# A change to a kernel

A Trainium2 kernel in raw Bass. Each change is traced through the code before it is run; then its result is given, and at the end why.

## The inputs

The reference program's inputs, by name, type and shape:

~~~text
x: float32 [128, 64, 128]
ctx_1024: float32 [128, 64, 128]
mask_BxSxS2_bf1: bool [128, 64, 64]
g_xattn: float32 [4]
g_ffn: float32 [4]
L0_xattn_Wq: float32 [128, 1024]
L0_xattn_Wk: float32 [128, 1024]
L0_xattn_Wv: float32 [128, 1024]
L0_xattn_Wo: float32 [1024, 128]
L0_ffn_W_sw: float32 [128, 8]
L0_ffn_b_sw: float32 [8]
L0_ffn_W1: float32 [8, 128, 512]
L0_ffn_b1: float32 [8, 512]
L0_ffn_W2: float32 [8, 512, 128]
L0_ffn_b2: float32 [8, 128]
L1_xattn_wq: float32 [128, 128]
L1_xattn_bq: float32 [128]
L1_xattn_wk: float32 [128, 128]
L1_xattn_bk: float32 [128]
L1_xattn_wv: float32 [128, 128]
L1_xattn_bv: float32 [128]
L1_xattn_wo: float32 [128, 128]
L1_xattn_bo: float32 [128]
L1_ffn_w1: float32 [512, 128]
L1_ffn_b1: float32 [512]
L1_ffn_w2: float32 [128, 512]
L1_ffn_b2: float32 [128]
L2_xattn_Wq: float32 [128, 128]
L2_xattn_bq: float32 [128]
L2_xattn_Wk: float32 [128, 128]
L2_xattn_bk: float32 [128]
L2_xattn_Wv: float32 [128, 128]
L2_xattn_bv: float32 [128]
L2_xattn_Wo: float32 [128, 128]
L2_xattn_bo: float32 [128]
L2_ffn_router_kernel_DE: float32 [128, 8]
L2_ffn_kernel_gating_EDF: float32 [8, 128, 256]
L2_ffn_kernel_up_EDF: float32 [8, 128, 256]
L2_ffn_kernel_down_EFD: float32 [8, 256, 128]
L3_xattn_Wq: float32 [128, 128]
L3_xattn_bq: float32 [128]
L3_xattn_Wk: float32 [128, 128]
L3_xattn_bk: float32 [128]
L3_xattn_Wv: float32 [128, 128]
L3_xattn_bv: float32 [128]
L3_xattn_Wo: float32 [128, 128]
L3_xattn_bo: float32 [128]
L3_ffn_Wg: float32 [128, 8]
L3_ffn_W1: float32 [8, 128, 512]
L3_ffn_b1: float32 [8, 512]
L3_ffn_W2: float32 [8, 512, 128]
L3_ffn_b2: float32 [8, 128]
~~~

## The kernel

This version passes the check below. Parts that the changes do not touch are left out, as marked.

~~~python
from contextlib import ExitStack
import numpy as np
import concourse.bass as bass
from concourse import mybir
P = 128
ALU = mybir.AluOpType
ACT = mybir.ActivationFunctionType
F32 = mybir.dt.float32
BF16 = mybir.dt.bfloat16
U8 = mybir.dt.uint8
I32 = mybir.dt.int32
U32 = mybir.dt.uint32
AX = mybir.AxisListType
BATCH, SEQ, D = 128, 64, 128
TOKENS = BATCH * SEQ
TILES = TOKENS // P
# ... lines 17 to 19 left out
FF = 512
FF2 = 256
SLOTS = 512
# ... lines 23 to 31 left out
C_IDENT, C_TRI, C_ONES, C_JMASK, C_ECOL, C_BLK, C_ITEM = 0, 128, 256, 384, 388, 396, 412
C_AMASK = C_ITEM + TOP2_TILES
C_TOKEN = C_AMASK + 8
C_COLS = C_TOKEN + TILES
R_X, R_XN, R_TOKEN, R_FIRST, R_LOGITS = 0, D, 2 * D, 2 * D + 1, 2 * D + 4
ROW = R_LOGITS + EXPERTS
# ... lines 38 to 54 left out
        self.eng, self.items, self.t, self.i, self.unroll, self.depth = eng, items, t, i, unroll, depth
        self.counts = {}
    def live(self, s):
        return self.i is not None or 0 <= self.t - s < self.items
    def par(self, s, buffers=2):
        return (self.t - s) % buffers
    def item(self, s):
        return self.t - s if self.i is None else self.i * self.unroll + (self.t - s)
    def done(self, s):
        if self.i is None:
            return max(0, min(self.t - s + 1, self.items))
        if s not in self.counts:
            self.counts[s] = self.eng.to_reg(self.i * self.unroll + (self.t - s + 1))
        return self.counts[s]
# ... lines 69 to 80 left out
def pipeline(eng, items, depth, emit, unroll=2):
    for t in range(items + depth - 1):
        emit(Step(eng, items, t))
def wait(eng, sem, count):
    if not (isinstance(count, int) and count <= 0):
        eng.wait_ge(sem, count)
class Phase:
# ... lines 88 to 94 stand in the diff
    def sb(self, name, shape, dt=F32):
        return self.ctx.enter_context(self.nc.sbuf_tensor(f"{self.name}_{name}", shape, dt))
    def ps(self, name, shape, dt=F32):
        return self.ctx.enter_context(self.nc.psum_tensor(f"{self.name}_{name}", shape, dt))
    def sem(self, name):
        self.held.append(self.nc.alloc_semaphore(f"{self.name}_{name}"))
        return self.held[-1]
    def sems(self, names):
        return [self.sem(n) for n in names.split()]
def load_inputs(nc, g, t):
    with ExitStack() as ctx:
# ... lines 106 to 112 stand in the diff
            sp.dma_start(gates_raw[:, 4:8], t["g_ffn"].partition_broadcast(P)).then_inc(gates_in, 16)
            sp.dma_start(g.const[:, :], t["consts"]).then_inc(loaded, 16)
# ... lines 115 to 128 left out
class Head:
    def __init__(self, ph, g, rows):
        self.g, self.rows = g, rows
        self.got = ph.sb("got", [P, 2, 2, 2, D])
        self.term = ph.sb("term", [P, 2, 2, D])
        self.arrived = [ph.sem(f"arrived{k}") for k in range(2)]
        self.terms_done, self.partly, self.combined = ph.sems("terms_done partly combined")
    def load(self, sp, t, s):
        for k in range(2):
            if t.live(s):
                wait(sp, self.terms_done, t.done(s + 2))
                first = k * TOKENS + t.item(s) * 2 * P
                sp.dma_start(self.got[:, t.par(s), k, :, :], self.rows[first:first + 2 * P].rearrange("(t p) d -> p t d", p=P)).then_inc(
                    self.arrived[t.par(s)], 16)
    def combine(self, nc, pool, t, s, ready, count):
        g, par, n = self.g, t.par(s), t.done(s)
        tiles = slice(t.item(s) * 2, t.item(s) * 2 + 2)
        xs = g.x[:, tiles, :]
        pool.wait_ge(ready, count)
        wait(pool, self.arrived[par], t.landed(s, 2))
        wait(pool, self.combined, t.done(s + 1))
        for k in range(2):
            last = nc.gpsimd.tensor_tensor(self.term[:, k, :, :], self.got[:, par, k, :, :], g.weight[k][:, tiles].unsqueeze(2).broadcast_to([P, 2, D]),
                                           ALU.mult)
        last.then_inc(self.terms_done, 1)
        pool.wait_ge(ready, count)
        wait(pool, self.terms_done, n)
        nc.gpsimd.tensor_tensor(self.term[:, 0, :, :], self.term[:, 0, :, :], self.term[:, 1, :, :], ALU.add).then_inc(self.partly, 1)
        pool.wait_ge(ready, count)
        wait(pool, self.partly, n)
        nc.gpsimd.tensor_tensor(xs, xs, self.term[:, 0, :, :], ALU.add).then_inc(self.combined, 1)
class Weigh:
    def __init__(self, ph, g, gate_col, tot=None):
        self.g, self.gate_col, self.tot = g, gate_col, tot
# ... lines 163 to 184 left out
        T, E, V = TILES, EXPERTS, nc.vector
# ... lines 186 to 188 left out
        done = [0]
# ... lines 190 to 255 left out
class Router:
    def __init__(self, ph, g, w, bias, kind, slots, tiles):
        self.g, self.w, self.bias, self.kind, self.slots, self.tiles = g, w, bias, kind, slots, tiles
# ... lines 259 to 270 left out
        self.chosen, self.before, self.of_batch = ph.sb("chosen", wide, BF16), ph.sb("before", [P, EXPERTS], BF16), ph.sb("of_batch", [P, EXPERTS])
        self.counts, self.ranked = ph.sb("counts", wide), ph.sb("ranked", wide)
        self.expert_base = ph.sb("expert_base", narrow)
        self.rank, self.slot, self.lost = (ph.sb(n, narrow) for n in ("rank", "slot", "lost"))
        (self.w_in, self.part, self.stats, self.eps, self.rstd_done, self.xn_done,
         self.chosen_done, self.put_done, self.chained, self.totalled) = ph.sems(
            "router_w_in tail_part tail_stats tail_eps tail_rstd_done tail_xn_done "
            "chosen_done put_done chained totalled")
# ... lines 279 to 285 stand in the diff
            sp.dma_start(self.bias_s[:, :], self.bias.partition_broadcast(P)).then_inc(self.w_in, 16)
    def prepare(self, nc, dve):
        g = self.g
        nc.vector.memset(self.chosen[:, :, :], 0.0)
        nc.vector.memset(self.before[:, :], 0.0)
        nc.vector.tensor_scalar(self.rev[:, :], g.const[:, C_ECOL:C_ECOL + EXPERTS], -1.0, float(EXPERTS), ALU.mult, ALU.add)
        nc.vector.tensor_scalar(self.base[:, :], g.const[:, C_ECOL:C_ECOL + EXPERTS], float(REGION), -1.0,
                                ALU.mult, ALU.add).then_inc(self.chained, 1)
        dve.wait_ge(self.chained, 1)
    def batch(self, t, s):
        return t.live(s) and (t.t - s) % self.nb == self.nb - 1
    def depth(self):
        return 5 + self.nb
# ... lines 299 to 358 left out
    def dve(self, nc, dve, t, s, updated, n_updated, read, n_read):
        g, k, V = self.g, self.tiles, nc.vector
# ... lines 361 to 425 left out
        if t.live(s + 1):
            wait(dve, self.rstd_done, n1)
            for tile in range(k):
                last = V.tensor_scalar(
                    g.xn[:, t.item(s + 1) * k + tile, :], g.x[:, t.item(s + 1) * k + tile, :],
                    self.mv[:, t.par(s + 1), tile, 0:1], self.rstd[:, t.par(s + 1), tile:tile + 1], ALU.subtract, ALU.mult)
            last.then_inc(self.xn_done, 1)
    def chain(self, count, name):
# ... lines 434 to 443 stand in the diff
def attention_split(nc, g, name, gate_col, wq, bq, wk, bk, wv, bv, wo, bo, kind, mask=None, head=None, stream=None, router=None, weights=None, out=None):
    ITEMS = TILES // 2
    SCALE = float(1.0 / np.sqrt(np.float32(8)))
    HIDE = float(2.0 ** 100)
    folded, stable = kind == "masked", kind == "stable"
    STAT, NORM, TURN, PROJ = 1, 2, 3, 4
    SCORE, PROB, OUT, STREAM = (5, 6, 7, 8) if stable else (5, 7, 8, 9)
    SLOTS_QK, SLOTS_CTX = 4, 8
    LAST = STREAM + 1
    with ExitStack() as ctx:
        ph = Phase(nc, ctx, name)
        head = head and Head(ph, g, head)
        tail = router and Router(ph, g, *router, 2)
        weigh = weights and Weigh(ph, g, weights)
        wq_s, wk_s, wv_s = ph.sb("wq", [P, D]), ph.sb("wk", [P, D]), ph.sb("wv", [P, D])
        wo_s = ph.sb("wo", [P, 2, D]) if folded else ph.sb("wo", [P, D])
        bq_s, bk_s, bq_scaled = ph.sb("bq", [P, 1]), ph.sb("bk", [P, 1]), ph.sb("bq_scaled", [P, 1])
        bk_masked = ph.sb("bk_masked", [P, 4])
        bv_s, bv_three, bo_s = ph.sb("bv", [P, 1]), ph.sb("bv_three", [P, 3]), ph.sb("bo", [1, D])
        bias, bias_rest = ph.sb("bias", [3, 2, D]), ph.sb("bias_rest", [3, 2, D])
        bias_part, bias_rows = ph.sb("bias_part", [3, 3, 2, D], BF16), ph.sb("bias_rows", [3, 2, D], BF16)
        minus_ones = ph.sb("minus_ones", [P, 64], BF16)
        ctx_t = ph.sb("ctx_t", [P, SLOTS_CTX, 256])
# ... lines 467 to 469 left out
        q_t, k_t = ph.sb("q_t", [P, SLOTS_QK, 256]), ph.sb("k_t", [P, SLOTS_QK, 256])
        q_m = ph.sb("q_m", [P, SLOTS_QK, 4, 256])
        k_m = None if stable else ph.sb("k_m", [P, SLOTS_QK, 4, 256])
        val = ph.sb("val", [P, 2, 2, 16, 2, 9])
# ... lines 474 to 477 left out
            split, top_d = ph.sb("split", [P, 4, 4, 8], BF16), ph.sb("top_d", [P, 2, 8, P], BF16)
# ... lines 479 to 481 left out
            mask_raw = ph.sb("mask_raw", [P, 2, TILES, 64], U8)
            hide = ph.sb("hide", [P, 2, TILES, 64], BF16)
        X, Z = ph.ps("X", [P, 4, 512]), ph.ps("Z", [P, 4, 512])
# ... lines 485 to 490 left out
        (weights_in, cleared, widened, bias_filled, bias_copied, bias_chained, ready, hidden, stats_part, stats_done, eps_done, rstd_done, xn_done, xv_filled, xv_drained, qk_filled, q_ready, qk_drained,
         scored, s_filled, top_done, hi_done, rest_done, mid_done, split_done, top_filled, diag_done, p_filled, relu_done, plus_done, log_done, prob_done, joined,
         o_filled, recip_done, o_drained, turned_filled, turned_drained, wo_filled, wo_drained, ranks_filled, ranks_drained) = ph.sems(
            "weights_in cleared widened bias_filled bias_copied bias_chained ready hidden stats_part stats_done eps_done rstd_done xn_done xv_filled xv_drained qk_filled q_ready qk_drained "
            "scored s_filled top_done hi_done rest_done mid_done split_done top_filled diag_done p_filled relu_done plus_done log_done prob_done joined "
            "o_filled recip_done o_drained turned_filled turned_drained wo_filled wo_drained ranks_filled ranks_drained")
        ctx_in = [ph.sem(f"ctx_in{k}") for k in range(SLOTS_CTX)]
# ... lines 498 to 504 stand in the diff
        T0 = STREAM
        DEPTH = LAST + 5 if tail else LAST
        XV_BEATS, TURNED_FROM = ITEMS + PROB - TURN, T0 + 2 if folded else OUT
        TURNED_BEATS = (ITEMS + (T0 + 2 if tail else OUT)) - TURNED_FROM
        RANKS_BEATS = ITEMS + 1
        def turns(t):
            return (not folded and t.live(OUT)) or (tail and t.live(T0 + 2))
        def ranks(t):
            return tail and (t.live(T0 + 3) or tail.batch(t, T0 + 4))
        def reused(t, s, slots):
# ... lines 515 to 520 stand in the diff
            sp.dma_start(bq_s[:, :], bq).then_inc(weights_in, 16)
            sp.dma_start(bk_s[:, :], bk).then_inc(weights_in, 16)
            if folded:
                sp.dma_start(bias[:, 0, :], bv.partition_broadcast(3)).then_inc(weights_in, 16)
                sp.dma_start(bias[:, 1, :], bo.partition_broadcast(3)).then_inc(weights_in, 16)
                for h in range(2):
                    sp.dma_start(wo_s[64 * h:64 * h + 64, :, :], wo).then_inc(weights_in, 16)
                for h in range(2):
                    sp.dma_start(mask_raw[:, h, :, :], mask[h]).then_inc(weights_in, 16)
            else:
                sp.dma_start(bv_s[:, :], bv.unsqueeze(1)).then_inc(weights_in, 16)
                sp.dma_start(bo_s[:, :], bo.unsqueeze(0)).then_inc(weights_in, 16)
# ... lines 533 to 560 stand in the diff
            if out is not None:
# ... lines 562 to 571 stand in the diff
                    tail.scatter(nc, pool, t, T0)
                if t.live(NORM):
                    wait(pool, stats_done, t.done(NORM))
                    nc.gpsimd.tensor_tensor(var_eps[:, t.par(NORM), :], mv[:, t.par(NORM), :, 1], g.eps[:, 0:2], ALU.add).then_inc(eps_done, 1)
                if tail:
                    tail.add_eps(nc, pool, t, T0 + 1)
                if t.live(NORM):
                    wait(pool, eps_done, t.done(NORM))
                    nc.gpsimd.tensor_tensor(rstd[:, t.par(NORM), :], var_eps[:, t.par(NORM), :], g.neg_half[:, 0:2],
                                            ALU.pow).then_inc(rstd_done, 1)
                if tail:
                    tail.root(nc, pool, t, T0 + 1)
                if head and t.live(1):
                    head.combine(nc, pool, t, 1, ready, 1)
# ... lines 586 to 634 stand in the diff
                    xs = g.x[:, t.item(STREAM) * 2:t.item(STREAM) * 2 + 2, :]
                    V.scalar_tensor_tensor(xs, WO, g.gate[:, gate_col:gate_col + 1], xs,
                                           ALU.mult, ALU.add).then_inc(wo_drained, 1)
# ... lines 638 to 658 left out
            def step(t):
# ... lines 660 to 701 left out
                if t.live(PROB) and stable:
                    wait(dve, plus_done, 4 * t.done(PROB))
                    wait(dve, prob_done, t.done(PROB))
                    V.tensor_tensor(soft[:, t.par(PROB), :, :], soft[:, t.par(PROB), :, :], prob_t[:, t.par(PROB), :, :], ALU.add).then_inc(joined, 1)
                if t.live(NORM):
                    normalise(t)
                if not folded:
# ... lines 709 to 716 stand in the diff
        @block.scalar
        def _(act):
            if stable:
                nc.scalar.preload_act_table_set("natural_log_exp_and_others")
            def step(t):
# ... lines 722 to 757 left out
                if turns(t):
                    wait(act, turned_filled, beats(t.t, TURNED_FROM, TURNED_BEATS))
                    if not folded and t.live(OUT):
                        last = nc.scalar.copy(ctx_out_t[:, t.par(OUT), :, :, :].rearrange("p t b q -> p b t q"),
                                              TURNED[:, 0:256].rearrange("p (b t q) -> p b t q", b=2, t=2))
# ... lines 763 to 780 stand in the diff
            def bank_read(t, r):
                if stable:
                    wait(pe, plus_done, 4 * t.done(PROB) - 3 + r)
                else:
                    wait(pe, prob_done, 4 * t.done(PROB) - 3 + r)
            def step(t):
                wait(pe, xv_drained, beats(t.t - 1, TURN, XV_BEATS))
                wait(pe, o_drained, t.done(OUT + 1))
                if t.live(PROB):
                    slot = t.par(PROB, SLOTS_QK)
# ... lines 791 to 909 left out
            def stream_out(t):
                if t.live(STREAM):
# ... lines 912 to 917 left out
                    if folded:
                        for tile in range(2):
                            nc.tensor.matmul(WO[:, tile, :], ones_bf, bias_rows[:, 1, :], start=True, stop=False)
                        for c in range(2):
                            for b in range(2):
                                for tile in range(2):
                                    rows = slice(64 * tile, 64 * tile + 64)
                                    last = nc.tensor.matmul(WO[64 * b:64 * b + 64, tile, :], ctx_out[rows, t.par(STREAM), b, c:P:2],
                                                            wo_s[rows, c, :], start=False, stop=c == 1)
                    else:
                        nc.tensor.matmul(WO, ones_bf, bias_rows[:, 1, :].unsqueeze(1).broadcast_to([3, 2, D]), start=True, stop=False)
                        for tile in range(2):
# ... lines 930 to 937 stand in the diff
def attention_wide(nc, g, t_in, router, dropped, later):
    ITEMS, DEPTH = TILES, 8
    SCALE = 1.0 / 8.0
    with ExitStack() as ctx:
        ph = Phase(nc, ctx, "l0")
        tail = Router(ph, g, *router, 1)
        wq_s, wk_s = ph.sb("wq", [P, 8, P]), ph.sb("wk", [P, 8, P])
        wv_s, wo_s = ph.sb("wv", [P, 2, 512]), ph.sb("wo", [P, 2, 8, D])
        ctx_t = ph.sb("ctx_t", [P, 4, P])
# ... lines 947 to 949 left out
        q_t, k_t = ph.sb("q_t", [P, 2, 8, P]), ph.sb("k_t", [P, 2, 8, P])
        val = ph.sb("val", [P, 2, 2, 8, 64])
# ... lines 952 to 961 left out
        weights_in, ready, emptied, filled_first, filled_later, mix_done = ph.sems("weights_in ready emptied filled_first filled_later mix_done")
        mix_stored = [ph.sem(f"mix_stored{k}") for k in range(2)]
        UNROLL = tail.nb
        tail.slots_clear = (filled_first, 16 * FILLS)
        ctx_in = [ph.sem(f"ctx_in{k}") for k in range(4)]
# ... lines 967 to 970 left out
        NAMES = "k0 k1 q0 q1 pt0 pt1 v0 v1".split()
        BANK = dict(k0=0, k1=1, q0=2, q1=3, pt0=0, pt1=1, v0=2, v1=0)
        MISC = R[:, 3, :]
# ... lines 974 to 980 stand in the diff
            return t.eng.to_reg(t.i * 32 + 16 * ((t.t - s) // 4 + 1))
        @block.sync
        def _(sp):
            wo_v = t_in["L0_wo"].rearrange("(c p) d -> p c d", p=P)
            sp.dma_start(wq_s[:, :, :], t_in["L0_wq"].rearrange("d (c n) -> d c n", c=8)).then_inc(weights_in, 16)
# ... lines 986 to 992 left out
            def step(t):
                if t.live(2):
                    wait(sp, filled["v1"], t.done(6))
                    sp.dma_start(ctx_t[:, t.par(2, 4), :], g.ctx_t[:, bass.ds(t.item(2) * P, P)]).then_inc(ctx_in[t.par(2, 4)], 16)
                if t.t < FILLS:
                    sp.dma_start(slots_v[0][t.t], empty[:, :, 0:slots_v[0].shape[3]]).then_inc(filled_first, 16)
                elif t.t < 2 * FILLS:
                    sp.dma_start(slots_v[1][t.t - FILLS], empty[:, :, :]).then_inc(filled_later, 16)
                if t.live(11):
                    wait(sp, mix_done, t.done(11))
                    sp.dma_start(dropped[t.item(11) * P:t.item(11) * P + P], mixed[:, t.par(11), :]).then_inc(mix_stored[t.par(11)], 16)
# ... lines 1004 to 1008 left out
        def _(pool):
            def step(t):
                n0, n5 = t.done(0), t.done(5)
                if t.live(5):
                    wait(pool, recip_done, n5)
                    nc.gpsimd.tensor_tensor(prob[:, t.par(5, 4), :, :, :], prob[:, t.par(5, 4), :, :, :],
                                            recip[:, t.par(5), :, :].unsqueeze(3).broadcast_to([P, 8, 2, 64]), ALU.mult).then_inc(scaled, 1)
                if t.live(0):
                    wait(pool, stats_done, n0)
                    nc.gpsimd.tensor_tensor(var_eps[:, t.par(0):t.par(0) + 1], mv[:, t.par(0), 1:2], g.eps[:, 0:1],
                                            ALU.add).then_inc(eps_done, 1)
                    wait(pool, eps_done, n0)
                    nc.gpsimd.tensor_tensor(rstd[:, t.par(0):t.par(0) + 1], var_eps[:, t.par(0):t.par(0) + 1],
                                            g.neg_half[:, 0:1], ALU.pow).then_inc(rstd_done, 1)
# ... lines 1023 to 1030 stand in the diff
        def _(dve):
            nc.vector.memset(empty[:, :, :], 0.0).then_inc(emptied, 1)
            dve.wait_ge(emptied, 1)
            nc.vector.memset(empty[:, :, R_TOKEN:R_TOKEN + 1], NOWHERE).then_inc(emptied, 1)
            dve.wait_ge(weights_in, 96)
            nc.vector.tensor_copy(top[:, 0, 0:2], g.const[:, 0:2]).then_inc(ready, 1)
            tail.prepare(nc, dve)
            def step(t):
# ... lines 1039 to 1094 left out
            def step(t):
                n3, n4, n5, n6 = (t.done(s) for s in range(3, 7))
                def copy_out(name, count, out, scale=1.0):
                    wait(act, filled[name], count)
                    nc.scalar.activation(out, R[:, BANK[name], :].rearrange("p (c n) -> p c n", c=out.shape[1]), ACT.Copy,
                                         scale=scale).then_inc(drained[name], 1)
                if t.live(3):
                    copy_out("k0", n3, k_t[:, t.par(3), 0:4, :])
                    copy_out("q0", n3, q_t[:, t.par(3), 0:4, :], SCALE)
                    copy_out("q1", n3, q_t[:, t.par(3), 4:8, :], SCALE)
                if t.live(6):
                    copy_out("pt0", n6, prob_t[:, 0:4, :])
                    copy_out("pt1", n6, prob_t[:, 4:8, :])
                if t.live(5):
                    copy_out("v0", n5, val[:, t.par(5), 0, :, :])
                    copy_out("v1", n5, val[:, t.par(5), 1, :, :])
                if t.live(6):
                    wait(act, o_filled, n6)
                    for b in range(2):
                        rows = slice(64 * b, 64 * b + 64)
                        last = nc.scalar.copy(out_t[rows, t.par(6), :, b, :], O[rows, 0, :, :])
                    last.then_inc(o0_drained, 1)
                if t.live(4):
                    flat = prob[:, t.par(4, 4), :, :, :].rearrange("p h a k -> p (h a k)")
                    wait(act, s_drained, n4)
                    nc.scalar.activation(flat, flat, ACT.Exp).then_inc(prob_ready, 1)
# ... lines 1121 to 1123 left out
        def _(pe):
            def step(t):
# ... lines 1126 to 1185 left out
                if t.live(2) or t.live(7) or t.live(10) or t.live(11) or ranks_next:
# ... lines 1187 to 1205 left out
                    if ranks_next:
                        wait(pe, tail.chosen_done, t.batches(12, tail.nb))
                        last = tail.count(nc, pe, t, 8, MISC[:, 3 * P + 8:3 * P + 72])
# ... lines 1209 to 1215 stand in the diff
    FC = 2 if dynamic else 4
    C = ERF_C if kind == "gelu" else 1.0
# ... lines 1218 to 1223 stand in the diff
        b1_s, b1_scaled, b2_s = ph.sb("b1", [P, 2, 4]), ph.sb("b1_scaled", [P, 2, 4]), ph.sb("b2", [P, 2, D])
        hid = ph.sb("hid", [P, 2, FC, SLOTS])
        act_gate = ph.sb("act_gate", [P, FC, SLOTS])
# ... lines 1227 to 1230 left out
        X, Y, H = ph.ps("X", [P, 512]), ph.ps("Y", [P, 512]), ph.ps("H", [P, 4, 512])
# ... lines 1232 to 1235 left out
        h_filled = [ph.sem(f"h_filled{c}") for c in range(4)]
        h_drained = [ph.sem(f"h_drained{c}") for c in range(4)]
# ... lines 1238 to 1244 stand in the diff
        def x_landed(t, s):
            return 16 * ((t.t - s) // XS + 1) if t.t >= s else 0
        @block.sync
        def _(sp):
            def step(t):
# ... lines 1250 to 1286 left out
        def _(pool):
            def step(t):
                if t.live(4):
                    for k in range(SUB):
                        if k == 0:
                            wait(pool, y_drained, t.done(4))
# ... lines 1293 to 1298 stand in the diff
                pool.wait_ge(stored[k], 16 * SUB * ITEMS // 2)
        @block.vector
        def _(dve):
            V = nc.vector
            V.tensor_scalar(gate_c[:, :], gate, 1.0 / C, None, ALU.mult)
            V.memset(act_gate[:, :, :], 0.0).then_inc(go, 1)
            def step(t):
                n1, n2, n3 = t.done(1), t.done(2), t.done(3)
                bias_landed = t.landed(2, 2)
# ... lines 1308 to 1313 stand in the diff
                    wait(dve, summed, n3)
# ... lines 1315 to 1349 left out
                if t.live(3):
# ... lines 1351 to 1354 left out
                    else:
                        wait(dve, based, n3)
                        for k in range(SUB):
                            last = V.scalar_tensor_tensor(y[:, t.par(3), k, :], Y[:, P * k:P * k + P],
# ... lines 1359 to 1370 stand in the diff
        def _(act):
            def step(t):
                n2, n3 = t.done(2), t.done(3)
                if t.live(2):
                    if gated:
                        wait(act, shifted, n2)
                        nc.scalar.activation(soft[:, t.par(2, XS), :, :], soft[:, t.par(2, XS), :, :], ACT.Exp).then_inc(soft_ready, 1)
                    for c in range(FC):
                        wait(act, h_filled[c], n2)
                        if dynamic:
                            wait(act, h_drained[c + 2], n3)
                            nc.scalar.activation(act_gate[:, c, :], H[:, c, :], ACT.Silu).then_inc(gate_ready[c], 1)
                        else:
                            wait(act, b1_ready, n2)
                            nc.scalar.activation(hid[:, t.par(2), c, :], H[:, c, :], ACT.Gelu if kind == "gelu" else ACT.Relu,
                                                 bias=b1_scaled[:, t.par(2), c:c + 1], scale=C).then_inc(h_drained[c], 1)
# ... lines 1387 to 1424 left out
def bitlinear_ffn(nc, g, t_in):
    ITEMS, DEPTH, RING = TILES // 2, 12, 8
    gate_col = 5
    with ExitStack() as ctx:
        ph = Phase(nc, ctx, "bit")
        w_raw = [ph.sb("w1_raw", [P, FF]), ph.sb("w2_raw", [P, FF])]
        w_q = [ph.sb("w1_q", [P, FF], BF16), ph.sb("w2_q", [P, FF], BF16)]
        b1_s, b2_s = ph.sb("b1", [P, FF]), ph.sb("b2", [P, D])
# ... lines 1433 to 1436 left out
        xn, hid = ph.sb("xn", [P, 4, 2, D]), ph.sb("hid", [P, 4, 2, FF])
# ... lines 1438 to 1441 left out
        mult, deq = ph.sb("mult", [P, RING, 4]), ph.sb("deq", [P, RING, 4])
# ... lines 1443 to 1446 left out
        XT, H = ph.ps("XT", [P, 512]), ph.ps("H", [P, 2, FF])
        HT, Y, W = ph.ps("HT", [P, 8, P]), ph.ps("Y", [P, 512]), ph.ps("W", [P, 512])
        (weights_in, chained, w_summed, w_totalled, ready, stats_part, stats_done, xn_done, x_big, h_big, squared, means, widened,
         rooted, unit_part, unit_done, inverted, mult_done, scaled, x_rounded, xt_filled, xt_drained, h_filled, h_read,
         hid_done, h_ssq, h_rounded, ht_filled, ht_drained, y_filled, y_read, y_added) = ph.sems(
# ... lines 1452 to 1458 stand in the diff
            return max(0, min(t, ROOTS))
# ... lines 1460 to 1469 left out
        def _(pool):
            G_ = nc.gpsimd
            def step(t):
# ... lines 1473 to 1489 left out
                if t.t >= 3:
# ... lines 1491 to 1494 left out
                    G_.tensor_tensor(unit[:, :], big[:, t.t % 4, :], root[:, slot, 2:6], ALU.mult).then_inc(unit_part, 1)
# ... lines 1496 to 1498 left out
                    G_.tensor_tensor(inv[:, :], unit[:, :], neg_one[:, :], ALU.pow).then_inc(inverted, 1)
# ... lines 1500 to 1505 stand in the diff
        @block.vector
# ... lines 1507 to 1626 left out
            def step(t):
                if t.live(6):
                    wait(pe, xt_drained, t.done(6))
                    wait(pe, h_read, t.done(7))
                    for k in range(2):
                        last = nc.tensor.matmul(H[:, k, :], xq_t[:, t.par(6), k, :], w_q[0][:, :], start=True, stop=True)
                    last.then_inc(h_filled, 1)
                if t.live(5):
                    wait(pe, x_rounded, t.done(5))
                    for k in range(2):
                        last = nc.tensor.transpose(XT[:, P * k:P * k + P], x_round[:, t.par(5), k, :], ident)
                    last.then_inc(xt_filled, 1)
                if t.live(10):
                    wait(pe, h_rounded, t.done(10))
                    wait(pe, ht_drained, t.done(11))
                    for k in range(8):
                        last = nc.tensor.transpose(HT[:, k, :], h_round[:, t.par(10), k // 4, P * (k % 4):P * (k % 4) + P], ident)
                    last.then_inc(ht_filled, 1)
                if t.live(11):
                    if not t.live(10):
                        wait(pe, ht_drained, t.done(11))
                    if not t.live(6):
                        wait(pe, y_read, t.done(12))
                    for k in range(8):
                        last = nc.tensor.matmul(Y[:, P * (k // 4):P * (k // 4) + P], hq_t[:, t.par(11), k, :],
                                                w_q[1][:, P * (k % 4):P * (k % 4) + P], start=k % 4 == 0, stop=k % 4 == 3)
                    last.then_inc(y_filled, 1)
# ... lines 1654 to 1657 left out
def build(nc, t, out):
    with ExitStack() as ctx:
# ... lines 1660 to 1662 left out
        g.const = ctx.enter_context(nc.sbuf_tensor("const_table", [P, C_COLS], F32))
# ... lines 1664 to 1667 left out
        g.ctx_t = t["ctx_t"]
# ... lines 1669 to 1678 left out
        slots0, slots3 = dram("slots0", TOKENS, R_LOGITS), dram("slots3", TOKENS, ROW)
        g.slots = dram("slots2", EXPERTS * REGION, R_LOGITS - R_XN)
# ... lines 1681 to 1686 left out
        attention_split(nc, g, "l2", 2, t["L2_wq"], t["L2_bq"], t["L2_wk"], t["L2_bk"], t["L2_wv"], t["L2_bv"],
                         t["L2_wo"], t["L2_bo"], "masked", t["mask"], router=(t["F2_wg"], None, "top2", g.slots), weights=6)
# ... lines 1689 to 1695 stand in the diff
    m = a["mask_BxSxS2_bf1"].view(np.uint8)
# ... lines 1697 to 1738 left out
~~~

## The check

Each version is built for the chip and then run in the instruction-level simulator with its race detector on. The run must end, and the outputs must be finite and agree with the reference within bounds. A version can fail by a data race, a semaphore race, a deadlock, NaN or inf, wrong values, a read of memory that it has not written, or a refusal by the build. The simulator fills memory that was never written with NaN and refuses most reads of bytes that still belong to an earlier tile.

## Change 1, to the kernel above

~~~diff
--- before.py
+++ after.py
@@ -88,7 +88,11 @@
     def __init__(self, nc, ctx, name):
         self.nc, self.ctx, self.name = nc, ctx, name
         self.held = []
-        ctx.callback(self.clear)
+        self.old, Phase.left = Phase.left, self.held
+    left = []
+    def clear_old(self):
+        if self.old:
+            self.nc.clear_and_free_semaphores(self.old)
     def clear(self):
         self.nc.clear_and_free_semaphores(self.held)
         self.nc.all_engine_barrier()
@@ -106,7 +110,7 @@
         ph = Phase(nc, ctx, "setup")
         gates_raw = ph.sb("gates_raw", [P, 8])
         loaded, tanh_done, gates_in = ph.sems("loaded tanh_done gates_in")
-        block = ctx.enter_context(nc.Block())
+        block = ctx.enter_context(nc.Block(no_gpsimd_drain=True))
         @block.sync
         def _(sp):
             sp.dma_start(gates_raw[:, 0:4], t["g_xattn"].partition_broadcast(P)).then_inc(gates_in, 16)
@@ -279,7 +283,8 @@
         self.sent = [ph.sem(f"sent{k}") for k in range(2)]
         self.slots_clear = None
         self.loads = 16 * (1 + (bias is not None))
-        self.ph, self.steps = ph, {}
+        links = {"first": (5, 6), "top2": (5, 12), "gated": (5, 5)}[kind]
+        self.steps = {(name, k): ph.sem(f"{name}{k}") for name, most in zip(("slots", "choice"), links) for k in range(1, most + 1)}
     def load(self, sp):
         sp.dma_start(self.w_s[:, :], self.w).then_inc(self.w_in, 16)
         if self.bias is not None:
@@ -434,10 +439,7 @@
         at = [0]
         def link():
             at[0] += 1
-            key = (name, at[0])
-            if key not in self.steps:
-                self.steps[key] = self.ph.sem(f"{name}{at[0]}")
-            return self.steps[key], count
+            return self.steps[name, at[0]], count
         return link
 def beats(t, first, n):
     return max(0, min(t - first + 1, n))
@@ -498,7 +500,7 @@
         q_masked = [ph.sem(f"q_masked{k}") for k in range(SLOTS_QK)]
         x_in = [ph.sem(f"x_in{k}") for k in range(8)] if stream is not None else None
         x_stored = ph.sem("x_stored")
-        block = ctx.enter_context(nc.Block())
+        block = ctx.enter_context(nc.Block(no_gpsimd_drain=True))
         ident = g.const[:, C_IDENT:C_IDENT + P]
         ones_bf = g.const_bf[0:3, C_ONES:C_ONES + P]
         LOADED = 16 * (8 + 3 * folded)
@@ -515,6 +517,29 @@
             return 16 * ((t.t - s) // slots + 1) if t.t >= s else 0
         @block.sync
         def _(sp):
+            def tokens(a, s, t):
+                return a[t.item(s) * 2 * P:t.item(s) * 2 * P + 2 * P].rearrange("(t p) d -> p t d", p=P)
+            def step(t):
+                if t.live(0) and x_in:
+                    sp.dma_start(g.x[:, t.item(0) * 2:t.item(0) * 2 + 2, :], tokens(stream, 0, t)).then_inc(x_in[t.par(0, 8)], 16)
+                if t.live(0) and head:
+                    head.load(sp, t, 0)
+                if t.live(2):
+                    wait(sp, xv_filled, beats(t.t - 10 + PROB, TURN, XV_BEATS) if t.t >= 10 else 0)
+                    slot = t.par(2, SLOTS_CTX)
+                    sp.dma_start(ctx_t[:, slot, :], g.ctx_t[:, t.item(2) * 256:t.item(2) * 256 + 256]).then_inc(ctx_in[slot], 16)
+                if t.live(PROJ):
+                    slot, before = t.par(PROJ, SLOTS_QK), PROJ + SLOTS_QK
+                    sp.wait_ge(cleared, 1)
+                    wait(sp, qk_drained if stable else q_ready, t.done(PROJ))
+                    wait(sp, p_filled, t.done(before))
+                    for j in range(4):
+                        sp.dma_start(q_m[j:P:4, slot, j, :], q_t[j:P:4, slot, :]).then_inc(q_masked[slot], 16)
+                if t.live(STREAM + 1) and out is not None:
+                    wait(sp, wo_drained, t.done(STREAM + 1))
+                    sp.dma_start(tokens(out, STREAM + 1, t), g.x[:, t.item(STREAM + 1) * 2:t.item(STREAM + 1) * 2 + 2, :]).then_inc(x_stored, 16)
+            for t in range(2):
+                step(Step(sp, ITEMS, t))
             sp.dma_start(wq_s[:, :], wq).then_inc(weights_in, 16)
             sp.dma_start(wk_s[:, :], wk).then_inc(weights_in, 16)
             sp.dma_start(wv_s[:, :], wv).then_inc(weights_in, 16)
@@ -533,28 +558,7 @@
                 sp.dma_start(wo_s[:, :], wo).then_inc(weights_in, 16)
             if tail:
                 tail.load(sp)
-            def tokens(a, s, t):
-                return a[t.item(s) * 2 * P:t.item(s) * 2 * P + 2 * P].rearrange("(t p) d -> p t d", p=P)
-            def step(t):
-                if t.live(0) and x_in:
-                    sp.dma_start(g.x[:, t.item(0) * 2:t.item(0) * 2 + 2, :], tokens(stream, 0, t)).then_inc(x_in[t.par(0, 8)], 16)
-                if t.live(0) and head:
-                    head.load(sp, t, 0)
-                if t.live(2):
-                    wait(sp, xv_filled, beats(t.t - 10 + PROB, TURN, XV_BEATS) if t.t >= 10 else 0)
-                    slot = t.par(2, SLOTS_CTX)
-                    sp.dma_start(ctx_t[:, slot, :], g.ctx_t[:, t.item(2) * 256:t.item(2) * 256 + 256]).then_inc(ctx_in[slot], 16)
-                if t.live(PROJ):
-                    slot, before = t.par(PROJ, SLOTS_QK), PROJ + SLOTS_QK
-                    sp.wait_ge(cleared, 1)
-                    wait(sp, qk_drained if stable else q_ready, t.done(PROJ))
-                    wait(sp, p_filled, t.done(before))
-                    for j in range(4):
-                        sp.dma_start(q_m[j:P:4, slot, j, :], q_t[j:P:4, slot, :]).then_inc(q_masked[slot], 16)
-                if t.live(STREAM + 1) and out is not None:
-                    wait(sp, wo_drained, t.done(STREAM + 1))
-                    sp.dma_start(tokens(out, STREAM + 1, t), g.x[:, t.item(STREAM + 1) * 2:t.item(STREAM + 1) * 2 + 2, :]).then_inc(x_stored, 16)
-            for t in range(ITEMS + STREAM + 1):
+            for t in range(2, ITEMS + STREAM + 1):
                 step(Step(sp, ITEMS, t))
             if weigh:
                 weigh.sync(sp)
@@ -562,10 +566,6 @@
                 sp.wait_ge(x_stored, 16 * ITEMS)
         @block.gpsimd
         def _(pool):
-            nc.gpsimd.memset(q_m[:, :, :, :], 0.0).then_inc(cleared, 1)
-            if folded:
-                pool.wait_ge(weights_in, LOADED)
-                nc.gpsimd.tensor_scalar(hide[:, 1, :, :], mask_raw[:, 1, :, :], HIDE, -HIDE, ALU.mult, ALU.add).then_inc(hidden, 1)
             def step(t):
                 if folded:
                     wait(pool, scored, t.done(SCORE))
@@ -586,49 +586,57 @@
                 if stable:
                     wait(pool, o_filled, t.done(OUT))
                     tail.scatter(nc, pool, t, T0)
-            pool.wait_ge(ready, 1)
-            if tail:
-                pool.wait_ge(tail.w_in, tail.loads)
-            pipeline(pool, ITEMS, T0 + tail.depth() if tail else NORM + 1, step)
+            def clear():
+                nc.gpsimd.memset(q_m[:, :, :, :], 0.0).then_inc(cleared, 1)
+                if folded:
+                    pool.wait_ge(weights_in, LOADED)
+                    nc.gpsimd.tensor_scalar(hide[:, 1, :, :], mask_raw[:, 1, :, :], HIDE, -HIDE, ALU.mult, ALU.add).then_inc(hidden, 1)
+            for t in range(ITEMS + (T0 + tail.depth() if tail else NORM + 1) - 1):
+                if t == 3:
+                    clear()
+                if t == 10:
+                    ph.clear_old()
+                step(Step(pool, ITEMS, t))
             if tail:
                 tail.finish(pool, ITEMS)
         @block.vector
         def _(dve):
             V = nc.vector
-            for b in range(2):
-                V.memset(val[64 * b:64 * b + 64, :, :, :, 1 - b, :], 0.0)
-                V.memset(val[64 * b:64 * b + 64, :, :, :, b, 8], 1.0)
-            if not stable:
-                V.memset(split[:, :, :, :], 0.0)
-                V.memset(minus_ones[:, :], -1.0)
-            dve.wait_ge(weights_in, LOADED)
-            V.tensor_scalar(bq_scaled[:, :], bq_s[:, :], SCALE, None, ALU.mult)
-            V.tensor_tensor(bk_masked[:, :], g.const[:, C_JMASK:C_JMASK + 4], bk_s[:, :].broadcast_to([P, 4]), ALU.mult)
-            if not folded:
-                V.tensor_copy(bv_three[:, :], bv_s[:, :].broadcast_to([P, 3])).then_inc(widened, 1)
-                dve.wait_ge(bias_filled, 1)
-                V.memset(bias[:, 0, :], 0.0)
-                V.tensor_copy(bias[:, 1, :], X[0:3, 1, 0:D]).then_inc(bias_copied, 1)
-                dve.wait_ge(bias_copied, 1)
-            V.tensor_copy(bias_part[:, 0, :, :], bias[:, :, :]).then_inc(bias_chained, 1)
-            dve.wait_ge(bias_chained, 1)
-            V.tensor_tensor(bias_rest[:, :, :], bias[:, :, :], bias_part[:, 0, :, :], ALU.subtract).then_inc(bias_chained, 1)
-            dve.wait_ge(bias_chained, 2)
-            V.tensor_copy(bias_part[:, 1, :, :], bias_rest[:, :, :]).then_inc(bias_chained, 1)
-            dve.wait_ge(bias_chained, 3)
-            V.tensor_tensor(bias_part[:, 2, :, :], bias_rest[:, :, :], bias_part[:, 1, :, :], ALU.subtract).then_inc(bias_chained, 1)
-            dve.wait_ge(bias_chained, 4)
-            V.tensor_scalar(bias[:, :, :], bias_part[:, 0, :, :], g.const[0:3, C_IDENT:C_IDENT + 1], None, ALU.mult).then_inc(bias_chained, 1)
-            dve.wait_ge(bias_chained, 5)
-            V.scalar_tensor_tensor(bias_rest[:, :, :], bias_part[:, 1, :, :], g.const[0:3, C_IDENT + 1:C_IDENT + 2], bias[:, :, :],
-                                   ALU.mult, ALU.add).then_inc(bias_chained, 1)
-            dve.wait_ge(bias_chained, 6)
-            V.scalar_tensor_tensor(bias_rows[:, :, :], bias_part[:, 2, :, :], g.const[0:3, C_IDENT + 2:C_IDENT + 3], bias_rest[:, :, :],
-                                   ALU.mult, ALU.add).then_inc(ready, 1)
-            if folded:
-                V.tensor_scalar(hide[:, 0, :, :], mask_raw[:, 0, :, :], HIDE, -HIDE, ALU.mult, ALU.add).then_inc(hidden, 1)
-            if tail:
-                tail.prepare(nc, dve)
+            def prepare():
+                for b in range(2):
+                    V.memset(val[64 * b:64 * b + 64, :, :, :, 1 - b, :], 0.0)
+                    V.memset(val[64 * b:64 * b + 64, :, :, :, b, 8], 1.0)
+                if not stable:
+                    V.memset(split[:, :, :, :], 0.0)
+                    V.memset(minus_ones[:, :], -1.0)
+                dve.wait_ge(weights_in, LOADED)
+                V.tensor_scalar(bq_scaled[:, :], bq_s[:, :], SCALE, None, ALU.mult)
+                V.tensor_tensor(bk_masked[:, :], g.const[:, C_JMASK:C_JMASK + 4], bk_s[:, :].broadcast_to([P, 4]), ALU.mult)
+                if not folded:
+                    V.tensor_copy(bv_three[:, :], bv_s[:, :].broadcast_to([P, 3])).then_inc(widened, 1)
+                    dve.wait_ge(bias_filled, 1)
+                    V.memset(bias[:, 0, :], 0.0)
+                    V.tensor_copy(bias[:, 1, :], X[0:3, 1, 0:D]).then_inc(bias_copied, 1)
+                    dve.wait_ge(bias_copied, 1)
+                V.tensor_copy(bias_part[:, 0, :, :], bias[:, :, :]).then_inc(bias_chained, 1)
+                dve.wait_ge(bias_chained, 1)
+                V.tensor_tensor(bias_rest[:, :, :], bias[:, :, :], bias_part[:, 0, :, :], ALU.subtract).then_inc(bias_chained, 1)
+                dve.wait_ge(bias_chained, 2)
+                V.tensor_copy(bias_part[:, 1, :, :], bias_rest[:, :, :]).then_inc(bias_chained, 1)
+                dve.wait_ge(bias_chained, 3)
+                V.tensor_tensor(bias_part[:, 2, :, :], bias_rest[:, :, :], bias_part[:, 1, :, :], ALU.subtract).then_inc(bias_chained, 1)
+                dve.wait_ge(bias_chained, 4)
+                V.tensor_scalar(bias[:, :, :], bias_part[:, 0, :, :], g.const[0:3, C_IDENT:C_IDENT + 1], None, ALU.mult).then_inc(bias_chained, 1)
+                dve.wait_ge(bias_chained, 5)
+                V.scalar_tensor_tensor(bias_rest[:, :, :], bias_part[:, 1, :, :], g.const[0:3, C_IDENT + 1:C_IDENT + 2], bias[:, :, :],
+                                       ALU.mult, ALU.add).then_inc(bias_chained, 1)
+                dve.wait_ge(bias_chained, 6)
+                V.scalar_tensor_tensor(bias_rows[:, :, :], bias_part[:, 2, :, :], g.const[0:3, C_IDENT + 2:C_IDENT + 3], bias_rest[:, :, :],
+                                       ALU.mult, ALU.add).then_inc(ready, 1)
+                if folded:
+                    V.tensor_scalar(hide[:, 0, :, :], mask_raw[:, 0, :, :], HIDE, -HIDE, ALU.mult, ALU.add).then_inc(hidden, 1)
+                if tail:
+                    tail.prepare(nc, dve)
             def update(t):
                 if t.live(STREAM):
                     wait(dve, wo_filled, t.done(STREAM))
@@ -709,8 +717,10 @@
                     statistics(t)
                 if tail:
                     tail.dve(nc, dve, t, T0, wo_drained, t.done(T0), ranks_drained, beats(t.t, T0 + 3, RANKS_BEATS))
-            dve.wait_ge(ready, 1)
             for t in range(ITEMS + DEPTH - 1):
+                if t == 3:
+                    prepare()
+                    dve.wait_ge(ready, 1)
                 step(Step(dve, ITEMS, t))
             if weigh:
                 weigh.vector(nc, dve, tail)
@@ -763,18 +773,20 @@
                     if tail and t.live(T0 + 2):
                         last = nc.scalar.copy(tail.xn_t[:, t.par(T0 + 2), :, :], TURNED[:, 256:512].rearrange("p (k n) -> p k n", n=P))
                     last.then_inc(turned_drained, 1)
-            act.wait_ge(ready, 1)
             for t in range(ITEMS + DEPTH - 1):
+                if t == 4:
+                    act.wait_ge(ready, 1)
                 step(Step(act, ITEMS, t))
             if weigh:
                 weigh.scalar(nc, act)
         @block.tensor
         def _(pe):
-            if not folded:
-                pe.wait_ge(weights_in, LOADED)
-                pe.wait_ge(widened, 1)
-                nc.tensor.matmul(X[0:3, 1, 0:D], bv_three[:, :], wo_s[:, :], start=True, stop=False)
-                nc.tensor.matmul(X[0:3, 1, 0:D], g.const[0:1, C_ONES:C_ONES + 3], bo_s[:, :], start=False, stop=True).then_inc(bias_filled, 1)
+            def bias_of_output():
+                if not folded:
+                    pe.wait_ge(weights_in, LOADED)
+                    pe.wait_ge(widened, 1)
+                    nc.tensor.matmul(X[0:3, 1, 0:D], bv_three[:, :], wo_s[:, :], start=True, stop=False)
+                    nc.tensor.matmul(X[0:3, 1, 0:D], g.const[0:1, C_ONES:C_ONES + 3], bo_s[:, :], start=False, stop=True).then_inc(bias_filled, 1)
             def scores_read(t):
                 if not stable:
                     wait(pe, top_done, t.done(SCORE))
@@ -930,8 +942,10 @@
                             last = nc.tensor.matmul(WO[:, tile, :], ctx_out_t[:, t.par(STREAM), tile, :, :].rearrange("p b q -> p (b q)"),
                                                     wo_s[:, :], start=False, stop=tile == 1)
                     last.then_inc(wo_filled, 1)
-            pe.wait_ge(ready, 1)
             for t in range(ITEMS + DEPTH - 1):
+                if t == 4:
+                    bias_of_output()
+                    pe.wait_ge(ready, 1)
                 step(Step(pe, ITEMS, t))
             if weigh:
                 weigh.tensor(nc, pe)
@@ -974,7 +988,7 @@
         filled = {n: ph.sem(n + "_filled") for n in NAMES}
         drained = {n: ph.sem(n + "_drained") for n in NAMES}
         ident = g.const[:, C_IDENT:C_IDENT + P]
-        block = ctx.enter_context(nc.Block())
+        block = ctx.enter_context(nc.Block(no_gpsimd_drain=True))
         def ctx_landed(t, s):
             if t.i is None:
                 return 16 * ((t.t - s) // 4 + 1) if t.t >= s else 0
@@ -1023,8 +1037,8 @@
                 tail.scatter(nc, pool, t, 8)
                 tail.add_eps(nc, pool, t, 8)
                 tail.root(nc, pool, t, 8)
+            ph.clear_old()
             pool.wait_ge(ready, 1)
-            pool.wait_ge(tail.w_in, tail.loads)
             pipeline(pool, ITEMS, 8 + tail.depth(), step, UNROLL)
             tail.finish(pool, ITEMS)
         @block.vector
@@ -1209,7 +1223,7 @@
                     last.then_inc(misc_filled, 1)
             pe.wait_ge(ready, 1)
             pipeline(pe, ITEMS, DEPTH + 5, step, UNROLL)
-def experts(nc, g, name, slots, rows, w1, b1, w2, b2, kind, gate_col):
+def experts(nc, g, name, slots, rows, w1, b1, w2, b2, kind, gate_col, last=False):
     dynamic, gated = kind == "silu", kind == "relu"
     ITEMS = TOP2_TILES if dynamic else SLOT_TILES
     DEPTH, XS = 5, 4
@@ -1218,6 +1232,8 @@
     XN, TOKEN, FIRST, LOGITS = (c - (R_XN if dynamic else 0) for c in (R_XN, R_TOKEN, R_FIRST, R_LOGITS))
     with ExitStack() as ctx:
         ph = Phase(nc, ctx, name)
+        if last:
+            ctx.callback(ph.clear)
         xs = ph.sb("xs", [P, XS, SUB, slots.shape[1]])
         xs_t = ph.sb("xs_t", [P, 2, SLOTS])
         w1_s, w2_s = ph.sb("w1", [P, 2, 4, P]), ph.sb("w2", [P, 2, FC, D])
@@ -1238,7 +1254,7 @@
         gate_ready = [ph.sem(f"gate_ready{c}") for c in range(2)]
         x_in = [ph.sem(f"x_in{k}") for k in range(XS)]
         w1_in, w2_in, stored = ([ph.sem(f"{n}{k}") for k in range(2)] for n in ("w1_in", "w2_in", "stored"))
-        block = ctx.enter_context(nc.Block())
+        block = ctx.enter_context(nc.Block(no_gpsimd_drain=not last))
         w1_v = w1.rearrange("e d (c f) -> e d c f", c=4)
         w2_v = w2.rearrange("e (c f) d -> e f c d", f=P)
         gate = g.gate[:, gate_col:gate_col + 1]
@@ -1293,6 +1309,7 @@
                         pool.indirect_dma_start(rows, bass.IndirectOffsetOnAxis(ap=idx[:, t.par(4, XS), k:k + 1], axis=0),
                                                 y[:, t.par(4), k, :], None, bounds_check=rows.shape[0] - 1, oob_is_err=False).then_inc(
                             stored[t.par(4)], 16)
+            ph.clear_old()
             pool.wait_ge(go, 1)
             pipeline(pool, ITEMS, DEPTH, step)
             for k in range(2):
@@ -1308,6 +1325,12 @@
                 out_bias_landed = t.landed(3, 2)
                 kept = t.landed(5, SUB)
                 b = t.par(1, XS)
+                if t.live(2) and dynamic:
+                    for c in range(FC):
+                        wait(dve, gate_ready[c], n2)
+                        wait(dve, h_filled[c + 2], n2)
+                        V.tensor_tensor(hid[:, t.par(2), c, :], act_gate[:, c, :], H[:, c + 2, :], ALU.mult).then_inc(
+                            h_drained[c + 2], 1)
                 if t.live(3) and gated:
                     wait(dve, soft_ready, n3)
                     V.tensor_reduce(by[:, t.par(3), :], soft[:, t.par(3, XS), :, :], AX.X, ALU.add).then_inc(summed, 1)
@@ -1359,12 +1382,6 @@
                                                           by[:, t.par(3), k:k + 1] if gated else gate_c[:, :], y[:, t.par(3), k, :],
                                                           ALU.mult, ALU.add)
                         last.then_inc(y_drained, 1)
-                if t.live(2) and dynamic:
-                    for c in range(FC):
-                        wait(dve, gate_ready[c], n2)
-                        wait(dve, h_filled[c + 2], n2)
-                        V.tensor_tensor(hid[:, t.par(2), c, :], act_gate[:, c, :], H[:, c + 2, :], ALU.mult).then_inc(
-                            h_drained[c + 2], 1)
             dve.wait_ge(go, 1)
             pipeline(dve, ITEMS, DEPTH, step)
         @block.scalar
@@ -1452,7 +1469,7 @@
             "weights_in chained w_summed w_totalled ready stats_part stats_done xn_done x_big h_big squared means widened "
             "rooted unit_part unit_done inverted mult_done scaled x_rounded xt_filled xt_drained h_filled h_read "
             "hid_done h_ssq h_rounded ht_filled ht_drained y_filled y_read y_added")
-        block = ctx.enter_context(nc.Block())
+        block = ctx.enter_context(nc.Block(no_gpsimd_drain=True))
         V = nc.vector
         ROOTS, SCALES = ITEMS + 8 - 1, ITEMS + 8 - 3
         def roots(t):
@@ -1500,6 +1517,7 @@
                     pool.wait_ge(inverted, scales(t.t))
                     G_.tensor_tensor(mult[:, slot, :], root[:, slot, 2:6], inv[:, :], ALU.mult).then_inc(mult_done, 1)
                     G_.tensor_tensor(deq[:, slot, :], unit[:, :], w_scale[:, :, :].rearrange("p n k -> p (n k)"), ALU.mult).then_inc(scaled, 1)
+            ph.clear_old()
             pool.wait_ge(ready, 1)
             for t in range(1, ITEMS + 8):
                 step(Step(pool, ITEMS, t))
@@ -1689,7 +1707,7 @@
         experts(nc, g, "experts2", g.slots, rows2, t["F2_w1"], None, t["F2_w2"], None, "silu", 6)
         attention_split(nc, g, "l3", 3, t["L3_wq"], t["L3_bq"], t["L3_wk"], t["L3_bk"], t["L3_wv"], t["L3_bv"],
                          t["L3_wo"], t["L3_bo"], "stable", head=rows2, router=(t["F3_wg"], None, "gated", slots3), out=out)
-        experts(nc, g, "experts3", slots3, out, t["F3_w1"], t["F3_b1"], t["F3_w2"], t["F3_b2"], "relu", 7)
+        experts(nc, g, "experts3", slots3, out, t["F3_w1"], t["F3_b1"], t["F3_w2"], t["F3_b2"], "relu", 7, last=True)
 def lay_out(a):
     o = {"x": a["x"].reshape(TOKENS, D), "ctx_t": a["ctx_1024"].reshape(TOKENS, D).T,
          "g_xattn": a["g_xattn"], "g_ffn": a["g_ffn"], "consts": constants()}
~~~

### Trace

1. The hunks, in the diff's order.
- `Phase`: the exit callback `clear` is dropped. `self.old, Phase.left = Phase.left, self.held` hands each phase its predecessor's semaphores, and `clear_old` clears them.
- `load_inputs`: the block gets `no_gpsimd_drain=True`.
- `Router.__init__`: `steps` is filled eagerly, with 5+6, 5+12 or 5+5 semaphores. `link` only indexes it.
- `attention_split`, block: `no_gpsimd_drain=True`.
- `attention_split`, sync: `step` moves up, and trips 0 and 1 are issued ahead of the weight loads.
- `attention_split`, gpsimd: the `q_m` memset and `hide[:,1]` move to t == 3 and `clear_old` goes at t == 10. The leading waits on `ready` and `tail.w_in` are removed.
- `attention_split`, vector: the constant setup becomes `prepare()`, called at t == 3 and followed by the `ready` wait.
- `attention_split`, scalar and tensor: the `ready` wait moves to t == 4. The tensor engine's bias matmuls into bank `X[...,1,...]` move with it.
- `attention_wide`: drain flag, `clear_old`, and the pool wait on `tail.w_in` removed.
- `experts`: `last` flag, drain flag and `clear_old`. The dynamic `hid` product moves ahead of the `y` work.
- `bitlinear_ffn`: drain flag and `clear_old`.
- `build`: `last=True` on experts3.

2. Is every phase's semaphore set cleared once? `load_inputs` is first, and its `old` is the initial empty list on a first build. Each of `attention_wide`, `attention_split`, `experts` and `bitlinear_ffn` calls `ph.clear_old()` once on the pool. experts3 clears its predecessor's set inside, and its own through `ctx.callback(ph.clear)`. If the module builds twice, `Phase.left` carries a stale list into the second setup phase, but `load_inputs` never calls `clear_old`, so the list is dropped.

3. Can an allocation reuse a semaphore while it is still uncleared? `clear_old` frees while the current block is being written. Names allocated in the current phase's constructors come before that. The only visible lazy allocation was `self.ph.sem(f"{name}{at[0]}")`, which is now eager. The next phase therefore reuses numbers only after a pool clear in this block. The order between blocks rests on the block's exit, whose code is not printed. The removed callback also issued its clear directly after that exit, but that alone does not prove the exit unchanged under the new flag.

4. Do two phases' semaphores fit? The named list in `attention_split` holds about 42. With `ctx_in` 8, `q_masked` 4, `x_in` 8 where there is a `stream`, `x_stored` 1 and a router of 22 or 29 where there is one, a phase has roughly 60 to 95. Two neighbouring phases stay under the 256 on the core, of which some are reserved. Left-out allocations keep this an estimate.

5. Sync engine, trips 0 and 1. At t=0 there are `x_in` loads or `head.load`, with `terms_done` at `done(2)` = 0, so no wait. At t=1 it is `done(2)` = max(0, min(0, 32)) = 0, again no wait. Stage 2 and PROJ are not live. Both trips issue without blocking, and the weight loads follow. At t=2 in a head phase, `head.load` waits for `terms_done >= 1`, but the weights are already issued, so `weights_in` can reach LOADED. The sync queue alone closes no cycle.

6. Folded phase l2 (no head). Pool trips 0 to 2 have `done(SCORE)` = 0. At t=2 the pool waits for `stats_done`, which comes from the vector engine's statistics at STAT = 1. Vector trips 0 to 2 need no `ready` in any printed line. At t=3 `prepare()` waits for `weights_in`, which sync issued after its trip 1. `TURN` = 3 work on the tensor engine needs `xn`, already normalised at t=2. PROJ is stage 4, where `ready` is taken. `q_m` is cleared by the pool at t=3, while sync at PROJ has `sp.wait_ge(cleared, 1)`. This phase finds its order.

7. Non-folded bias setup. Vector `prepare()` at t=3 waits for `bias_filled`. The tensor engine issues it at t=4, before step 4 and after step 3. Does tensor step 3 need anything from the vector engine after `prepare`? Tensor step 3 transposes item 0, normalised by the vector engine in step 2. Drain waits at t=3 are zero: `beats(2, 3, ...)` = 0. The scalar engine also reaches t=4 before waiting. If the vector engine has passed trip 2, this closes. Whether TURN's output overlaps bank 1 of `X` depends on left-out lines.

8. Can the vector engine pass trip 2 in the head phase l3? The pool's step calls `head.combine(nc, pool, t, 1, ready, 1)` when `t.live(1)`, so at t=1. Inside, the first line is `pool.wait_ge(ready, count)` with count 1. The pool is therefore held in trip 1 until `ready >= 1`. The old code raised `ready` before the vector loop started, so this wait was already met. Now the sole printed increment is `bias_rows ... .then_inc(ready, 1)`, inside `prepare()`, which the vector engine issues only when `t == 3`.

9. What do vector trips 1 and 2 need from the pool? Trip 2 runs `if t.live(NORM): normalise(t)`, with NORM = 2 and item 0. Its body is left out, but it normalises with `rstd`, written by the pool as `... ALU.pow).then_inc(rstd_done, 1)` in pool trip 2. That instruction stands behind pool trip 1's `combine` in the same queue; the Trainium skill calls the Pool queue strict FIFO. Statistics at stage 1 must also see the updated `g.x`, which `combine` writes with `then_inc(self.combined, 1)`, also behind the `ready` wait. The pool's own `wait(pool, stats_done, 1)` at t=2 adds another link.

10. Could another engine raise `ready`? The scalar and tensor engines only wait for it at t=4. Sync has no increment of it. `tail.prepare` increments `chained`. The cycle is: pool trip 1 waits for `ready`; `ready` needs vector trip 3; vector trip 2 (or 1) waits for the `rstd_done` or `combined` that the pool has not issued. No timing breaks it. l3 passes `head=rows2`, so the branch is taken.

11. Remaining places. The removed `tail.w_in` waits leave `w_s` and `bias_s` to be guarded by left-out tensor or vector lines. If no wait there covers those loads, a race in l0 would come earlier; the deciding lines are left out. In `experts`, the moved product writes `hid` and raises `h_drained[c+2]`. It needs `gate_ready` at n2, from the scalar engine's Silu, which waits for `h_drained[c+2]` only at n3, the previous item. The tensor engine's Y for stage 3 precedes or follows that independently of the vector order as far as printed. `H` stays one bank per c.

12. Weighing. The circular wait in l3 is certain on every schedule, given that `normalise` or the statistics wait for their inputs. The possible `w_s` race is earlier in program order but rests on unseen lines. The forecast is that the run stops in l3, with the pool in `combine` and the vector engine before its trip 3.

Verdict before the run: it deadlocks (chance of passing: 5 in 100).

### Result

The version deadlocked.

~~~text
DeadlockException: Deadlock detected!
simulate(): machine quiescent with 22 timeline(s) still parked — deadlock:
  core 0 I-34509: parked on SemWait { wait: SyncWait { sync_type: semaphore, id: 105, ant_name: Some("l3_terms_done"), wait_mode: sem_ge_imm, wait_value: Some(1), wait_reg: None }, receive_overhead_ns: 0 }
  core 0 I-34972: parked on SemWait { wait: SyncWait { sync_type: semaphore, id: 136, ant_name: Some("l3_ready"), wait_mode: sem_ge_imm, wait_value: Some(1), wait_reg: None }, receive_overhead_ns: 8 }
  core 0 I-35885: parked on SemWait { wait: SyncWait { sync_type: semaphore, id: 107, ant_name: Some("l3_combined"), wait_mode: sem_ge_imm, wait_value: Some(1), wait_reg: None }, receive_overhead_ns: 7 }
[cut]
~~~

## Trying a fix

Steps 8 to 10 found it: `l3_ready` at 1 is `combine`'s wait, `l3_combined` at 1 likely the statistics', `l3_terms_done` at 1 sync's trip 2. The message is cut. `combine` reads nothing from `prepare()`, so its call needs no count of `ready`.

~~~diff
--- before.py
+++ after.py
@@ -149,5 +149,5 @@
         tiles = slice(t.item(s) * 2, t.item(s) * 2 + 2)
         xs = g.x[:, tiles, :]
-        pool.wait_ge(ready, count)
+        wait(pool, ready, count)
         wait(pool, self.arrived[par], t.landed(s, 2))
         wait(pool, self.combined, t.done(s + 1))
@@ -156,8 +156,8 @@
                                            ALU.mult)
         last.then_inc(self.terms_done, 1)
-        pool.wait_ge(ready, count)
+        wait(pool, ready, count)
         wait(pool, self.terms_done, n)
         nc.gpsimd.tensor_tensor(self.term[:, 0, :, :], self.term[:, 0, :, :], self.term[:, 1, :, :], ALU.add).then_inc(self.partly, 1)
-        pool.wait_ge(ready, count)
+        wait(pool, ready, count)
         wait(pool, self.partly, n)
         nc.gpsimd.tensor_tensor(xs, xs, self.term[:, 0, :, :], ALU.add).then_inc(self.combined, 1)
@@ -583,5 +583,5 @@
                     tail.root(nc, pool, t, T0 + 1)
                 if head and t.live(1):
-                    head.combine(nc, pool, t, 1, ready, 1)
+                    head.combine(nc, pool, t, 1, ready, 0)
                 if stable:
                     wait(pool, o_filled, t.done(OUT))
~~~

With count 0 the helper `wait` emits nothing, so pool trip 1 needs only `arrived`, which sync's trip 0 supplies. `combined` then frees the vector engine, which reaches trip 3 and `prepare()`. The tensor engine's bias matmuls at t == 4 follow its step 3, so `bias_filled` should come. What remains is a fault in l3 or experts3 that the deadlock hid, such as bank 1 of `X` or the new block exits; a pass is likelier. Chance of passing: 77 in 100.

The patched version passed the check.

The run confirms that the deadlock is gone and the check passes with the rest of the change kept; no hunk was tested alone, and the patched version was not run on a chip. It cures the fault and gives up nothing, leaving three dead waits and two parameters. "`l3_ready` at 1 is `combine`'s wait" is only likely as a reading of that line: the scalar engine waits for that count at `t == 4`. The passing run, which differs only in `combine`'s waits on `ready`, shows that those waits were part of the circle. "needs only `arrived`" omits Pool's own `terms_done` and `partly`.

## Why change 1 failed

The rule comes from the code: a wait is met only by an increment that can be issued without it. In the kernel before the change, `ready` was raised ahead of the vector loop, so Pool's wait could always end. By the code's circular wait a chip would hang as well; not run there.

The trace in hindsight. The trace's forecast was right, and steps 8 to 10 decided it. Step 8 has one slip: "the first line is `pool.wait_ge(ready, count)`". It is the first wait; assignments precede it.

Steps 4, 7, 9 and 11 rest partly on left-out lines. Step 9 offered both `rstd_done` and `combined`; the message shows the second. The failing run reached l3, so nothing in l0 or l2 stopped it first. The patched version keeps the removed `tail.w_in` waits of step 11 removed, and keeps the `clear_old` semaphore clears and the drain flag; the check reports no fault from them.

To carry over. When one-time setup moves from before a pipelined loop into a later trip, list every wait on its semaphore, inside helpers such as `combine` too. Check that nothing the setup's increment needs is queued behind such a wait: neither what the setup itself waits for nor what the earlier trips of its own engine wait for, directly or through other engines.
